# A change to a kernel

A Trainium2 kernel in raw Bass. Each change is traced through the code before it is run; then its result is given, and at the end why.

## The inputs

From the reference program:

~~~python
kernel_name = 'mk_perceiver_d1_seqx_r4_0eb1a5'
~~~

The reference program's inputs, by name, type and shape:

~~~text
x: float32 [1, 256, 256]
ctx_2048: float32 [1, 4096, 512]
mask_BxS2_if0: int32 [1, 4096]
L0_xattn_W_in: float32 [256, 256]
L0_xattn_b_in: float32 [256]
L0_xattn_g_res: float32 [256]
L0_xattn_g_init: float32 [512]
L0_attn_ln1_g: float32 [256]
L0_attn_ln1_b: float32 [256]
L0_attn_ln2_g: float32 [256]
L0_attn_ln2_b: float32 [256]
L0_attn_rms_in_w: float32 [256]
L0_attn_Wq: float32 [256, 256]
L0_attn_Wk: float32 [256, 256]
L0_attn_Wv: float32 [256, 512]
L0_attn_conv_q_w: float32 [256, 4]
L0_attn_conv_k_w: float32 [256, 4]
L0_attn_conv_v_w: float32 [512, 4]
L0_attn_Wa: float32 [256, 4]
L0_attn_dt_bias: float32 [4]
L0_attn_A_log: float32 [4]
L0_attn_Wb: float32 [256, 4]
L0_attn_Wg: float32 [256, 512]
L0_attn_o_norm_w: float32 [128]
L0_attn_Wo: float32 [512, 256]
L0_attn_W2: float32 [256, 256]
L0_attn_b2: float32 [256]
L0_ffn_Wr: float32 [256, 8]
L0_ffn_Wi: float32 [8, 256, 256]
L0_ffn_Wo: float32 [8, 256, 256]
~~~

## The kernel

This version passes the check below. Parts that the changes do not touch are left out, as marked.

~~~python
import concourse.bass as bass
from concourse import mybir
from contextlib import ExitStack
import numpy as np
T, D, P = 256, 256, 128
H, KD, VD, TAPS = 4, 64, 128, 4
E, LENS, CTXD = 8, 4096, 512
NBLK = T // P
LCOL = LENS // P
LN_EPS, RMS_EPS, QK_EPS = 1e-5, 1e-5, 1e-6
QC, KC, VC, GC, ABC, WCOLS = 0, 256, 512, 1024, 1536, 1544
LEVELS = (2, 4, 8, 16, 32)
ATANH = (1 / 15, 1 / 13, 1 / 11, 1 / 9, 1 / 7, 1 / 5, 1 / 3)
CONST = {}
_at = 0
for _name, _width in (("reset", 3 * LCOL), ("tri_lt", P), ("ident", P), ("iota16", 16), ("scol", 2),
                      ("mask_d", 16), ("mask_lt", 16), ("idxdesc", E), ("headones", 2),
                      ("decay", 3 * P), ("tri_le", P), ("tri_gt", P),
                      ("levels", 64 * (1 + len(LEVELS))), ("ident64", 64)):
    CONST[_name] = (_at, _at + _width)
    _at += _width
NFIRST = CONST["decay"][0]
NCONST = _at
G_RES, RMS_W, O_W, CONV, NCOLS = 0, 2, 4, 5, 5 + 8 * TAPS
R_GINIT, R_LN1G, R_LN1B, R_LN2G, R_LN2B, R_DTB, R_ALOG, NROWS = 0, 256, 512, 768, 1024, 1280, 1284, 1288
def shape_constants():
    c = np.zeros((P, NCONST), np.float32)
    def put(name, a):
        c[:a.shape[0], CONST[name][0]:CONST[name][1]] = a
    i = np.arange(P)
    put("ident", np.eye(P))
    put("tri_le", i[:, None] <= i[None])
    put("tri_gt", i[:, None] > i[None])
    put("tri_lt", i[:, None] < i[None])
    a, b = -np.expm1(-0.001), np.exp(-0.001)
    t = np.arange(T)
    lag = t[None, :] - t[:, None]
    L = np.where(lag >= 0, b * a ** np.maximum(lag, 0), 0.0)
    put("decay", np.concatenate([L[:P, :P], L[:P, P:], L[P:, P:]], 1))
    j = np.arange(64)
    masks = []
    for m in (1,) + LEVELS:
        up = (j[:, None] // m + 1 == j[None] // m) & (j[:, None] // m % 2 == 0)
        masks.append(np.tile(-up.astype(np.float32), (2, 1)))
    put("levels", np.concatenate(masks, 1))
    put("ident64", np.tile(np.eye(64), (2, 1)))
    put("headones", i[:, None] // KD == np.arange(2)[None])
    put("scol", i[:, None] + 1 + P * np.arange(2)[None])
    put("iota16", np.tile(np.arange(16), (P, 1)))
    put("idxdesc", np.tile(np.arange(E, 0, -1), (P, 1)))
    put("mask_d", np.eye(16))
    put("mask_lt", np.arange(16)[:, None] < np.arange(16)[None])
    put("reset", np.tile((np.arange(3 * LCOL) % LCOL != 0), (P, 1)))
    return c
def program(nc, A_x, A_ctx, A_lens, A_consts, A_cols, A_rows, A_brow, A_win, A_wcat, A_wo, A_w2, A_wr, A_wit, A_fwo, out):
    f32, bf16, i32 = mybir.dt.float32, mybir.dt.bfloat16, mybir.dt.int32
    ALU, ACT, AX = mybir.AluOpType, mybir.ActivationFunctionType, mybir.AxisListType
    ctx = ExitStack()
    with ctx:
        def sb(name, shape, dt=f32):
            return ctx.enter_context(nc.sbuf_tensor(name, shape, dt))
        def sem(name):
            return ctx.enter_context(nc.semaphore(name))
        x_in = sb("x_in", [P, NBLK, D])
        ctx_in = sb("ctx_in", [P, NBLK, CTXD])
        lens_in = sb("lens_in", [P, LCOL], i32)
        consts = sb("consts", [P, NCONST])
        cols = sb("cols", [P, NCOLS])
        rows = sb("rows", [P, NROWS])
        brow = sb("brow", [1, 2, D])
        win = sb("win", [P, 2, D])
        wcat = sb("wcat", [P, 2, WCOLS])
        wo = sb("wo", [P, H, D])
        w2 = sb("w2", [P, 2, D])
        wr = sb("wr", [P, 2, E])
        wit = sb("wit", [P, E, 2, D])
        fwo = sb("fwo", [P, E, 2, D])
        ones = sb("ones", [P, P])
        eps = sb("eps", [P, 3])
        warm = sb("warm", [P, 1])
        def C(name, parts=P):
            return consts[0:parts, CONST[name][0]:CONST[name][1]]
        ident = C("ident")
        def level_mask(i, r=slice(0, P)):
            at = CONST["levels"][0] + 64 * i
            return consts[r, at:at + 64].unsqueeze(1).broadcast_to([r.stop - r.start, H, 64])
# ... lines 87 to 91 left out
        xT = sb("xT", [P, 2, T])
# ... lines 93 to 108 left out
        lo2 = sb("lo2", [P, LCOL], i32)
        tf = sb("tf", [P, 5, LCOL])
        pos = sb("pos", [P, LCOL], i32)
        pos_hi = sb("pos_hi", [P, LCOL], i32)
        pos_lo = sb("pos_lo", [P, LCOL], i32)
        oh_hi = sb("oh_hi", [P, LCOL, 16], bf16)
        oh_lo = sb("oh_lo", [P, LCOL, 16], bf16)
        bound = sb("bound", [16, 16])
        bscan = sb("bscan", [16, 16])
        prer = sb("prer", [16, 16, 16])
        cumr = sb("cumr", [16, 16, 16])
        gT = sb("gT", [P, 2, T])
        x1 = sb("x1", [P, NBLK, D])
        st1 = sb("st1", [P, NBLK, 6])
        mv1 = sb("mv1", [P, NBLK, 2])
        sd1 = sb("sd1", [P, 2, NBLK])
        rs1 = sb("rs1", [P, 2, NBLK])
        y = sb("y", [P, NBLK, D])
        z0 = sb("z0", [P, NBLK, D])
        z = sb("z", [P, NBLK, D])
        zss = sb("zss", [P, NBLK])
        zsd = sb("zsd", [P, NBLK])
        zrs = sb("zrs", [P, NBLK])
        hh = xn
        hT = sb("hT", [P, 2, T])
# ... lines 134 to 161 left out
        X = sb("X", [P, NBLK, H, 64])
        XT = sb("XT", [P, NBLK, H, 64])
        U = sb("U", [P, NBLK, H, 64])
        U128 = sb("U128", [64, NBLK, H, 64])
        XTF = sb("XTF", [P, NBLK, H, P])
        vp = sb("vp", [P, NBLK, H, VD])
        F = sb("F", [P, NBLK, H, VD])
# ... lines 169 to 189 left out
        st3 = sb("st3", [P, NBLK, 6])
        mv3 = sb("mv3", [P, NBLK, 2])
        ve3 = sb("ve3", [P, NBLK])
        rs3 = sb("rs3", [P, NBLK])
        minus_half = sb("minus_half", [P, 1])
        x3 = xn
        x3T = hT
        lmax = sb("lmax", [P, NBLK])
        lsh = sb("lsh", [P, NBLK, E])
        pe_ = sb("pe_", [P, NBLK, E])
        psum_ = sb("psum_", [P, NBLK])
        prec = sb("prec", [P, NBLK])
        top = sb("top", [P, 2, NBLK])
        eqm = sb("eqm", [P, 2, NBLK, E])
        scr = sb("scr", [P, 2, NBLK, E])
        first = sb("first", [P, 2, NBLK])
        hot = sb("hot", [P, 2, NBLK, E])
        rest = sb("rest", [P, NBLK, E])
        both = sb("both", [P, NBLK, E])
        wgt0 = sb("wgt0", [P, NBLK, E])
        wgt = sb("wgt", [P, NBLK, E])
        acc = cs
        B = [ctx.enter_context(nc.psum_tensor(f"B{i}", [P, 512], f32)) for i in range(8)]
        names = """ld_x ld_ctx ld_lens ld_consts ld_cols ld_rows ld_brow ld_win ld_wcat ld_wo ld_w2 ld_wr st_out
            ones_set eps_set var_a xn_ready cs_ready limbs_summed onehots_ready bounds_ready onehot_t dep_ready
            x1_copied y_ready z0_ready var_1 z_ready hh_ready xT0 xT1 hT0 hT1 ctx_ss sd_ctx sd_a sd_b sd_z z_ss x_turned dep_done
            limb_offsets bound_counts cum_rows x1_done hh_turned ab_done gate_done ea_ready exp_a expA_ready
            decay_mm decay_exp masked_e ksq_ready kse_ready ksr_ready qsq_ready kk_done at_ready a_turned ats_ready
            x_base0 x_base1 xt_base0 xt_base1 u_done u_ready x_done x_ready xt_ready xt64_done xt64_ready u128_done u128_ready
            xt128_done xt128_ready xtf_diag v_turned vp_ready qk_done pt_ready qe_ready f_done r_done r_ready
            o_done osq_ready oms_ready sd_o og_ready og_turned ogt_ready enc_done base_ready var_2 sd_2 h2_ready
            h2_turned h2t0 h2t1 w2_done gelu_ready x2_ready var_3 rs_3 x3_ready x3_turned x3t0 x3t1 logits_done
            lsh_ready pe_ready moe_done moe_used wp_done wp_ready dve_step pool_step conv_pool conv_q
            f_ready0 f_ready1 g_masked0 g_masked1 g_ready gate_mm k0_done k1_done kss_done ld_first pool_set
            q0_done q1_done qss_done silu_k silu_q silu_v v01_done v23_done v_copied tap_last0 tap_last1 tap_last2
            tap_last3 conv_k""".split()
        S = {n: sem(n) for n in names}
        ld_moe = [sem(f"ld_moe{i}") for i in range(4)]
# ... lines 228 to 233 left out
        EARLY = 3
        wp_bank = (B[6], B[7], B[6], B[5], B[4], B[6], B[4], B[5])
        UB, XB = (B[1], B[6]), (B[7], B[0])
# ... lines 237 to 244 left out
        sum_bank = (B[1], B[6])
        moe_bank = (B[1], B[6], B[2], B[3])
        @block.sync
        def _(sp_):
            sp_.dma_start(x_in[:], A_x.rearrange("(b p) d -> p b d", p=P)).then_inc(S["ld_x"], 16)
            sp_.dma_start(consts[:, 0:NFIRST], A_consts[:, 0:NFIRST]).then_inc(S["ld_first"], 16)
            sp_.dma_start(ctx_in[:], A_ctx.rearrange("(b p) d -> p b d", p=P)).then_inc(S["ld_ctx"], 16)
            sp_.dma_start(win[:], A_win).then_inc(S["ld_win"], 16)
            sp_.dma_start(wit[:, 0:2], A_wit[:, 0:2]).then_inc(ld_moe[0], 16)
            sp_.dma_start(fwo[:, 0:2], A_fwo[:, 0:2]).then_inc(ld_moe[0], 16)
            sp_.dma_start(wcat[:], A_wcat).then_inc(S["ld_wcat"], 16)
            for i in range(1, 4):
                sp_.dma_start(wit[:, 2 * i:2 * i + 2], A_wit[:, 2 * i:2 * i + 2]).then_inc(ld_moe[i], 16)
                sp_.dma_start(fwo[:, 2 * i:2 * i + 2], A_fwo[:, 2 * i:2 * i + 2]).then_inc(ld_moe[i], 16)
            sp_.dma_start(wo[:], A_wo).then_inc(S["ld_wo"], 16)
            sp_.dma_start(w2[:], A_w2).then_inc(S["ld_w2"], 16)
            sp_.dma_start(wr[:], A_wr).then_inc(S["ld_wr"], 16)
            for b in range(NBLK):
                sp_.wait_ge(S["moe_used"], E * (b + 1))
                sp_.dma_start(out[b * P:(b + 1) * P, :], acc[:, b]).then_inc(S["st_out"], 16)
            sp_.wait_ge(S["st_out"], 16 * NBLK)
        @block.gpsimd
        def _(pool):
            n = [0]
            def link(ins):
                ins.then_inc(S["pool_step"], 1)
                n[0] += 1
                pool.wait_ge(S["pool_step"], n[0])
            pool.memset(eps[:, 0:1], RMS_EPS)
            pool.memset(eps[:, 1:2], LN_EPS * LN_EPS)
            pool.memset(eps[:, 2:3], QK_EPS).then_inc(S["eps_set"], 1)
            pool.memset(ones[:], 1.0).then_inc(S["ones_set"], 1)
            pool.memset(minus_half[:], -0.5)
            link(pool.memset(half[:], 0.5))
            for b in range(NBLK):
                pool.memset(XTF[64:P, b, :, 0:64], 0.0).then_inc(S["pool_set"], 1)
                pool.wait_ge(S["pool_set"], b + 1)
            for i in range(2):
                pool.wait_ge(S["silu_k"], i + 1)
                pool.tensor_tensor(ksq[:, i], sv[:, 2 + i], sv[:, 2 + i], ALU.mult).then_inc(S["ksq_ready"], 1)
            pool.wait_ge(S["ld_consts"], 16)
            pool.wait_ge(S["g_ready"], 1)
            pool.tensor_tensor(gM[:, 1], C("tri_le").unsqueeze(1).broadcast_to([P, H, P]),
                               g[:, 1].unsqueeze(2).broadcast_to([P, H, P]), ALU.mult).then_inc(S["g_masked1"], 1)
            def convolve(tile, i):
                for lag in range(TAPS):
                    c = CONV + TAPS * tile + TAPS - 1 - lag
                    o = cv[:, tile] if lag == 0 else vtap[:, lag - 1, lag:T]
                    mul = pool.tensor_scalar(o, vraw[:, i, 0:T - lag], cols[:, c:c + 1], 0.0, ALU.mult, ALU.add)
                    link(mul)
                    if lag == 0:
                        continue
                    add = pool.tensor_tensor(cv[:, tile, lag:T], cv[:, tile, lag:T], o, ALU.add)
                    if lag < TAPS - 1:
                        link(add)
                add.then_inc(S["conv_pool"], 1)
            pool.wait_ge(S["at_ready"], 4)
            for i in range(2):
                r = slice(64 * i, 64 * i + 64)
                link(pool.tensor_tensor(U[r, 0], AT1[r, :, r], level_mask(0, r), ALU.mult))
            pool.tensor_tensor(XT[:, 0], U[:, 0], C("ident64").unsqueeze(1).broadcast_to([P, H, 64]), ALU.add)\
                .then_inc(S["xt_base0"], 1)
            pool.wait_ge(S["v_copied"], 1)
            convolve(6, 0)
            pool.wait_ge(S["conv_pool"], 1)
            convolve(7, 1)
            pool.wait_ge(S["kse_ready"], 1)
            pool.tensor_tensor(ksr[:], kse[:], half[:], ALU.pow).then_inc(S["ksr_ready"], 1)
            for b in range(NBLK):
                pool.wait_ge(S["at_ready"], 4 * (b + 1))
                e = E1[:, :, 0:P] if b == 0 else E2[:]
                pool.tensor_tensor(e, e, C("tri_le").unsqueeze(1).broadcast_to([P, H, P]), ALU.mult)\
                    .then_inc(S["masked_e"], 1)
            pool.wait_ge(S["v_copied"], 2)
            pool.wait_ge(S["conv_pool"], 2)
            convolve(4, 0)
            pool.wait_ge(S["conv_pool"], 3)
            convolve(5, 1)
            for b in range(NBLK):
                pool.wait_ge(S["var_3"], b + 1)
                link(pool.tensor_tensor(ve3[:, b:b + 1], mv3[:, b, 1:2], eps[:, 0:1], ALU.add))
                pool.tensor_tensor(rs3[:, b:b + 1], ve3[:, b:b + 1], minus_half[:], ALU.pow).then_inc(S["rs_3"], 1)
        @block.scalar
        def _(act):
            act.dma_start(lens_in[:], A_lens.rearrange("(p c) -> p c", p=P)).then_inc(S["ld_lens"], 16)
            act.dma_start(cols[:], A_cols).then_inc(S["ld_cols"], 16)
            act.dma_start(brow[:], A_brow).then_inc(S["ld_brow"], 16)
            act.dma_start(consts[:, NFIRST:], A_consts[:, NFIRST:]).then_inc(S["ld_consts"], 16)
            act.dma_start(rows[:], A_rows.partition_broadcast(P)).then_inc(S["ld_rows"], 16)
            def evac_wp(e):
                act.wait_ge(S["wp_done"], e + 1)
                act.activation(wp[:, :, e], wp_bank[e][:].rearrange("p (m d) -> p m d", m=2), ACT.Copy)\
                    .then_inc(S["wp_ready"], 1)
            act.wait_ge(S["eps_set"], 1)
            act.activation(warm[:], eps[:, 0:1], ACT.Sqrt)
            act.wait_ge(S["var_a"], 1)
            act.activation(sd[:], mv[:, :, 1], ACT.Sqrt, scale=1.0 + RMS_EPS, bias=eps[:, 1:2]).then_inc(S["sd_a"], 1)
            act.wait_ge(S["ld_ctx"], 16)
            act.activation(sqj[:], ctx_in[:, 0], ACT.Square, accum_out=css[:, 0:1]).then_inc(S["ctx_ss"], 1)
            act.activation(sqj2[:], ctx_in[:, 1], ACT.Square, accum_out=css[:, 1:2]).then_inc(S["ctx_ss"], 1)
            act.wait_ge(S["ctx_ss"], 2)
            act.activation(csd[:], css[:], ACT.Sqrt, scale=1.0 / CTXD, bias=eps[:, 0:1]).then_inc(S["sd_ctx"], 1)
            act.wait_ge(S["x_turned"], 2)
            act.wait_ge(S["ld_cols"], 16)
            act.activation(xT[:, 1], B[1][:, 0:T], ACT.Copy, scale=cols[:, G_RES + 1:G_RES + 2]).then_inc(S["xT1"], 1)
            act.wait_ge(S["var_1"], 1)
            act.activation(sd1[:, 0], mv1[:, :, 1], ACT.Sqrt, bias=eps[:, 0:1]).then_inc(S["sd_b"], 1)
            act.activation(sd1[:, 1], mv1[:, :, 1], ACT.Sqrt, scale=1.0 + LN_EPS, bias=eps[:, 1:2]).then_inc(S["sd_b"], 1)
            evac_wp(0)
            for b in range(NBLK):
                act.wait_ge(S["z_ready"], b + 1)
                act.activation((sqj if b == 0 else sqj2)[:, 0:D], z[:, b], ACT.Square, accum_out=zss[:, b:b + 1])\
                    .then_inc(S["z_ss"], 1)
            act.wait_ge(S["z_ss"], 2)
            act.activation(zsd[:], zss[:], ACT.Sqrt, scale=1.0 / D, bias=eps[:, 2:3]).then_inc(S["sd_z"], 1)
            for b in range(NBLK):
                act.wait_ge(S["z0_ready"], b + 1)
                act.activation(x1[:, b], B[3 + b][:, 0:D], ACT.Copy).then_inc(S["x1_copied"], 1)
            act.wait_ge(S["hh_turned"], 2)
            act.activation(hT[:, 1], B[1][:, 0:T], ACT.Copy, scale=cols[:, RMS_W + 1:RMS_W + 2]).then_inc(S["hT1"], 1)
            evac_wp(1)
            evac_wp(2)
            act.wait_ge(S["ld_rows"], 16)
            act.activation(expA[:], rows[:, R_ALOG:R_ALOG + H], ACT.Exp).then_inc(S["expA_ready"], 1)
            def last_tap(tile, done):
                act.wait_ge(S[done], 1)
                at = tile_at.get(tile, 0)
                act.activation(cv[:, tile], tile_bank[tile][:, at:at + T], ACT.Copy,
                               scale=cols[:, CONV + TAPS * tile + 3:CONV + TAPS * tile + 4]).then_inc(S[f"tap_last{tile}"], 1)
            def silu(tile, conv, done):
                act.wait_ge(S[conv[0]], conv[1])
                act.activation(sv[:, tile], cv[:, tile], ACT.Silu).then_inc(S[done], 1)
            act.wait_ge(S["ea_ready"], 1)
            act.activation(ex[:], ea[:], ACT.Exp).then_inc(S["exp_a"], 1)
            last_tap(2, "k0_done")
            last_tap(3, "k1_done")
            def silu_gate(b):
                act.wait_ge(S["gate_mm"], b + 1)
                act.activation(sg[:, b].rearrange("p h v -> p (h v)"), gate_bank[b][:], ACT.Silu)\
                    .then_inc(S["gate_done"], 1)
            def copy_v(i, done):
                act.wait_ge(S[done], 1)
                if i == 1:
                    act.wait_ge(S["conv_pool"], 2)
                act.activation(vraw[:].rearrange("p i t -> p (i t)"), B[4][:], ACT.Copy)\
                    .then_inc(S["v_copied"], 1)
# ... lines 391 to 394 left out
            def decay(i, o):
                act.wait_ge(S["decay_mm"], i + 1)
                act.activation(o, decay_bank[i][:].rearrange("p (h t) -> p h t", h=H), ACT.Exp)\
                    .then_inc(S["decay_exp"], 1)
# ... lines 399 to 436 left out
            def square_o(b):
                for p_ in range(2):
                    act.wait_ge(S["o_done"], 2 * b + p_ + 1)
                    act.activation(osq[:, b, 2 * p_:2 * p_ + 2].rearrange("p h v -> p (h v)"),
                                   o_bank[b][p_][:, 0:256], ACT.Square).then_inc(S["osq_ready"], 1)
# ... lines 442 to 464 left out
            for b in range(NBLK):
                act.wait_ge(S["w2_done"], b + 1)
                act.activation(ge[:, b], sum_bank[b][:, 0:D], ACT.Gelu).then_inc(S["gelu_ready"], 1)
            act.activation(warm[:], eps[:, 0:1], ACT.Exp)
            evac_wp(6)
# ... lines 470 to 472 left out
            act.wait_ge(S["lsh_ready"], 1)
            act.activation(pe_[:], lsh[:], ACT.Exp).then_inc(S["pe_ready"], 1)
        @block.tensor
        def _(pe):
            mm = pe.matmul
            def turn(src, banks, ready, done):
                for k in range(2):
                    for b in range(NBLK):
                        if k == 0:
                            pe.wait_ge(S[ready], b + 1)
                        ins = pe.transpose(banks[k][:, b * P:(b + 1) * P], src[:, b, k * P:(k + 1) * P], ident)
                    ins.then_inc(S[done], 1)
            def moe_product(e, halves=(0, 1)):
                pe.wait_ge(ld_moe[e // 2], 32)
                if e == 2:
                    pe.wait_ge(S["wp_ready"], 1)
                for m in halves:
                    for k in range(2):
                        ins = mm(wp_bank[e][:, m * D:(m + 1) * D], wit[:, e, k, m * P:(m + 1) * P], fwo[:, e, k],
                                 start=(k == 0), stop=(k == 1))
                if m == 1:
                    ins.then_inc(S["wp_done"], 1)
            pe.wait_ge(S["ld_first"], 16)
            pe.wait_ge(S["limbs_summed"], 1)
            mm(small[:, 0:3], C("tri_lt"), lscan[:, :, LCOL - 1], start=True, stop=True).then_inc(S["limb_offsets"], 1)
            pe.wait_ge(S["ones_set"], 1)
            pe.wait_ge(S["ld_brow"], 16)
            pe.wait_ge(S["ld_x"], 16)
            for b in range(NBLK):
                mm(B[3 + b][:, 0:D], ones[0:1, :], brow[0:1, 0], start=True, stop=False)
                mm(B[3 + b][:, 0:D], ident, x_in[:, b], start=False, stop=False)
            turn(xn, (B[0], B[1]), "xn_ready", "x_turned")
            pe.wait_ge(S["xT0"], 1)
            pe.wait_ge(S["xT1"], 1)
            pe.wait_ge(S["ld_win"], 16)
            for b in range(NBLK):
                for k in range(2):
                    mm(B[3 + b][:, 0:D], xT[:, k, b * P:(b + 1) * P], win[:, k], start=False, stop=False)
            pe.wait_ge(S["onehots_ready"], 2)
            for i in range(LCOL):
                ins = mm(small[0:16, 0:16], oh_hi[:, i], oh_lo[:, i], start=(i == 0), stop=(i == LCOL - 1))
            ins.then_inc(S["bound_counts"], 1)
            pe.wait_ge(S["ld_consts"], 16)
            pe.wait_ge(S["cs_ready"], 2)
            mm(B[2][:, 0:D], C("decay")[:, 0:P], cs[:, 0], start=True, stop=True)
            mm(B[2][:, D:2 * D], C("decay")[:, P:2 * P], cs[:, 0], start=True, stop=False)
            mm(B[2][:, D:2 * D], C("decay")[:, 2 * P:3 * P], cs[:, 1], start=False, stop=True).then_inc(S["dep_done"], 1)
            pe.wait_ge(S["bounds_ready"], 1)
            mm(small[:, 0:T], ones[0:16, :], cumr[:].rearrange("p a b -> p (a b)"), start=True, stop=True)\
                .then_inc(S["cum_rows"], 1)
            pe.wait_ge(S["onehot_t"], 2)
            pe.wait_ge(S["dep_ready"], 1)
            for b in range(NBLK):
                for k in range(2):
                    ins = mm(B[3 + b][:, 0:D], gT[:, k, b * P:(b + 1) * P], dep[:, k], start=False, stop=(k == 1))
                ins.then_inc(S["x1_done"], 1)
            moe_product(0)
            moe_product(1)
            moe_product(2, (0,))
            turn(hh, (B[0], B[1]), "hh_ready", "hh_turned")
            moe_product(2, (1,))
            pe.wait_ge(S["hT0"], 1)
            pe.wait_ge(S["hT1"], 1)
            pe.wait_ge(S["ld_wcat"], 16)
            for b in range(NBLK):
                for k in range(2):
                    ins = mm(small[:, 8 * b:8 * b + 8], hT[:, k, b * P:(b + 1) * P], wcat[:, k, ABC:ABC + 8],
                             start=(k == 0), stop=(k == 1))
            ins.then_inc(S["ab_done"], 1)
            def project(tile):
                at, c = tile_at.get(tile, 0), tile_col[tile]
                for k in range(2):
                    ins = mm(tile_bank[tile][:, at:at + T], wcat[:, k, c:c + P], hT[:, k], start=(k == 0), stop=(k == 1))
                return ins
            project(2).then_inc(S["k0_done"], 1)
            pe.wait_ge(S["y_ready"], 2)
            project(3).then_inc(S["k1_done"], 1)
            for b in range(NBLK):
# ... lines 551 to 556 left out
            def squares(sq, col, done):
                for b in range(NBLK):
                    for i in range(2):
                        at = col + H * b + 2 * i
                        ins = mm(small[:, at:at + 2], sq[:, i, b * P:(b + 1) * P], C("headones"), start=True, stop=True)
                ins.then_inc(S[done], 1)
            def gram(a0, done, parities=(0, 1)):
                for odd in parities:
                    r = slice(64 * odd, 64 * odd + 64)
                    for blk in range(NBLK):
                        for i in range(2):
                            at, t = (2 * blk + i) * P, slice(blk * P, (blk + 1) * P)
                            ins = mm(gram_bank[odd][:, at:at + P], sv[r, 2 + i, t], sv[r, a0 + i, t],
                                     start=True, stop=True)
                    ins.then_inc(S[done], 1)
            def cross_gram(a0, done):
                for odd in range(2):
                    r = slice(64 * odd, 64 * odd + 64)
                    for i in range(2):
                        ins = mm(cross_bank[odd][:, i * P:(i + 1) * P], sv[r, 2 + i, 0:P], sv[r, a0 + i, P:T],
                                 start=True, stop=True)
                    ins.then_inc(S[done], 1)
# ... lines 579 to 591 left out
            def turn_a(b):
                pe.wait_ge(S["at_ready"], 4 * (b + 1))
                if b == 0:
                    pe.wait_ge(S["gate_done"], 2)
                for h in range(H):
                    src = AT1[:, h, 0:P] if b == 0 else AT2[:, h]
                    ins = pe.transpose(XB[b][:, h * P:(h + 1) * P], src, ident)
                ins.then_inc(S["a_turned"], 1)
# ... lines 600 to 608 left out
            def tiles64(b, fn):
                for h in range(H):
                    for i in range(2):
                        ins = fn(h, slice(64 * i, 64 * i + 64))
                return ins
            def double_u(level, b):
                if level == 0:
                    pe.wait_ge(S["ats_ready"], b + 1)
                    pe.wait_ge(S[f"xt_base{b}"], 1)
                else:
                    pe.wait_ge(S["xt_ready"], 2 * (level - 1) + b + 1)
                tiles64(b, lambda h, r: mm(UB[b][r, 64 * h:64 * h + 64], Ats[r, b, h, r], XT[r, b, h],
                                           start=True, stop=True)).then_inc(S["u_done"], 1)
            def double_x(level, b):
                pe.wait_ge(S["u_ready"], 2 * level + b + 1)
                tiles64(b, lambda h, r: mm(XB[b][r, 64 * h:64 * h + 64], U[r, b, h], X[r, b, h],
                                           start=False, stop=True, skip_group_check=True))\
                    .then_inc(S["x_done"], 1)
            def turn_v(b):
                pe.wait_ge(S["wp_ready"], 5)
                pe.wait_ge(S["silu_v"], 4)
                if b == 1:
                    pe.wait_ge(S["qe_ready"], 1)
                for h in range(H):
                    ins = pe.transpose(v_bank[b][:, h * P:(h + 1) * P], sv[:, 4 + h, b * P:(b + 1) * P], ident)
                ins.then_inc(S["v_turned"], 1)
            for level in range(len(LEVELS)):
# ... lines 636 to 653 left out
                for b in range(NBLK):
                    double_x(level, b)
                    if level == len(LEVELS) - 1:
                        tiles64(b, lambda h, r: mm(UB[b][r, 256 + 64 * h:256 + 64 * h + 64], X[r, b, h], U[r, b, h],
                                                   start=True, stop=True)).then_inc(S["xt64_done"], 1)
                if level == 0:
                    project(1).then_inc(S["q1_done"], 1)
# ... lines 661 to 680 left out
            for b in range(NBLK):
# ... lines 682 to 686 left out
                ins.then_inc(S["xt128_done"], 1)
            def heads(banks, p_, lhs, rhs, start=True, stop=True):
                for i in range(2):
                    h = 2 * p_ + i
                    ins = mm(banks[p_][:, i * VD:(i + 1) * VD], lhs(h), rhs[:, h], start=start, stop=stop,
                             skip_group_check=True)
                return ins
# ... lines 694 to 726 left out
                mm(sum_bank[b][:, 0:D], ident, y[:, b], start=True, stop=False)
            for b in range(NBLK):
                pe.wait_ge(S["og_ready"], 4 * (b + 1))
                for h in range(H):
                    ins = pe.transpose(turn_bank[b][:, h * P:(h + 1) * P], og[:, b, h], ident)
                ins.then_inc(S["og_turned"], 1)
            pe.wait_ge(S["ld_wo"], 16)
            for b in range(NBLK):
                pe.wait_ge(S["ogt_ready"], b + 1)
                for h in range(H):
                    ins = mm(sum_bank[b][:, 0:D], ogT[:, b, h], wo[:, h], start=False, stop=(h == H - 1))
                ins.then_inc(S["enc_done"], 1)
                if b == 0:
                    moe_product(6, (0,))
            for b in range(NBLK):
                pe.wait_ge(S["base_ready"], b + 1)
                mm(sum_bank[b][:, 0:D], ones[0:1, :], brow[0:1, 1], start=True, stop=False)
            turn(h2, turn_bank, "h2_ready", "h2_turned")
            moe_product(6, (1,))
            pe.wait_ge(S["ld_w2"], 16)
            pe.wait_ge(S["h2t0"], 1)
            pe.wait_ge(S["h2t1"], 1)
            for b in range(NBLK):
                for k in range(2):
                    ins = mm(sum_bank[b][:, 0:D], h2T[:, k, b * P:(b + 1) * P], w2[:, k], start=False, stop=(k == 1))
                ins.then_inc(S["w2_done"], 1)
            moe_product(7)
            turn(x3, turn_bank, "x3_ready", "x3_turned")
            pe.wait_ge(S["ld_wr"], 16)
            pe.wait_ge(S["wp_ready"], 8)
            pe.wait_ge(S["x3t0"], 1)
# ... lines 758 to 776 left out
        def _(dve):
            n = [0]
            def mark(ins):
                ins.then_inc(S["dve_step"], 1)
                n[0] += 1
                return n[0]
            def need(k):
                dve.wait_ge(S["dve_step"], k)
            def link(ins):
                need(mark(ins))
            ts, tt, stt = dve.tensor_scalar, dve.tensor_tensor, dve.scalar_tensor_tensor
            dve.wait_ge(S["ld_x"], 16)
            for b in range(NBLK):
                k = mark(dve.bn_stats(st[:, b], x_in[:, b]))
            dve.wait_ge(S["ld_lens"], 16)
            ts(limb[:, 0], lens_in[:], 2047, None, ALU.bitwise_and)
            need(k)
# ... lines 794 to 799 left out
            dve.tensor_tensor_scan(lscan[:].rearrange("p l c -> p (l c)"), C("reset"),
                                   limb[:].rearrange("p l c -> p (l c)"), 0.0, ALU.mult, ALU.add)\
                .then_inc(S["limbs_summed"], 1)
            dve.wait_ge(S["sd_a"], 1)
            link(dve.reciprocal(rstd[:], sd[:]))
            dve.wait_ge(S["var_a"], 1)
            ts(xn[:, 0], x_in[:, 0], mv[:, 0, 0:1], rstd[:, 0:1], ALU.subtract, ALU.mult).then_inc(S["xn_ready"], 1)
            dve.wait_ge(S["limb_offsets"], 1)
            dve.wait_ge(S["limbs_summed"], 1)
            k = mark(tt(csum[:], lscan[:], small[:, 0:3].unsqueeze(2).broadcast_to([P, 3, LCOL]), ALU.add))
            ts(xn[:, 1], x_in[:, 1], mv[:, 1, 0:1], rstd[:, 1:2], ALU.subtract, ALU.mult).then_inc(S["xn_ready"], 1)
            need(k)
            k = mark(ts(ca0[:], csum[:, 0], 11, None, ALU.logical_shift_right))
# ... lines 813 to 819 left out
            k = mark(tt(s2_[:], csum[:, 2], ca1[:], ALU.add))
            dve.wait_ge(S["x_turned"], 1)
            dve.wait_ge(S["ld_cols"], 16)
            ts(xT[:, 0], B[0][:, 0:T], cols[:, G_RES:G_RES + 1], None, ALU.mult).then_inc(S["xT0"], 1)
            need(k)
            link(ts(lo2[:], s2_[:], 1023, None, ALU.bitwise_and))
# ... lines 826 to 834 left out
            for oh, p_ in ((oh_hi, pos_hi), (oh_lo, pos_lo)):
                tt(oh[:], p_[:].unsqueeze(2).broadcast_to([P, LCOL, 16]),
                   C("iota16").unsqueeze(1).broadcast_to([P, LCOL, 16]), ALU.is_equal).then_inc(S["onehots_ready"], 1)
            dve.wait_ge(S["sd_ctx"], 1)
            link(dve.reciprocal(crs[:], csd[:]))
            for b in range(NBLK):
                ts(cs[:, b], ctx_in[:, b, 0:D], crs[:, b:b + 1], None, ALU.mult).then_inc(S["cs_ready"], 1)
            dve.wait_ge(S["bound_counts"], 1)
            link(ts(bound[:], small[0:16, 0:16], 1.0, None, ALU.min))
            dve.wait_ge(S["ones_set"], 1)
            link(dve.tensor_tensor_scan(bscan[:], ones[0:16, 0:16], bound[:], 0.0, ALU.mult, ALU.add))
            link(tt(prer[:], bscan[:].unsqueeze(1).broadcast_to([16, 16, 16]),
                    C("mask_d", 16).unsqueeze(2).broadcast_to([16, 16, 16]), ALU.mult))
            stt(cumr[:], C("mask_lt", 16).unsqueeze(2).broadcast_to([16, 16, 16]), bscan[:, 15:16], prer[:],
                ALU.mult, ALU.add).then_inc(S["bounds_ready"], 1)
            dve.wait_ge(S["dep_done"], 1)
            dve.wait_ge(S["ld_rows"], 16)
            tt(dep[:], B[2][:].rearrange("p (b d) -> p b d", b=2),
               rows[:, R_GINIT:R_GINIT + D].unsqueeze(1).broadcast_to([P, 2, D]), ALU.mult).then_inc(S["dep_ready"], 1)
            dve.wait_ge(S["cum_rows"], 1)
            for k in range(2):
# ... lines 856 to 861 left out
            dve.bn_aggr(mv1[:, 0], st1[:, 0])
            dve.bn_aggr(mv1[:, 1], st1[:, 1]).then_inc(S["var_1"], 1)
            dve.wait_ge(S["var_1"], 1)
            for b in range(NBLK):
# ... lines 866 to 892 left out
            def tap(tile, lag, done=None):
                if lag == 1:
                    dve.wait_ge(S[f"tap_last{tile}"], 1)
                else:
                    need(tap_at[tile])
                c, at = CONV + TAPS * tile + TAPS - 1 - lag, tile_at.get(tile, 0)
                ins = stt(cv[:, tile, lag:T], tile_bank[tile][:, at:at + T - lag], cols[:, c:c + 1], cv[:, tile, lag:T],
                          ALU.mult, ALU.add)
                if lag < TAPS - 1:
                    tap_at[tile] = mark(ins)
                else:
                    ins.then_inc(S[done], 1)
# ... lines 905 to 942 left out
            def scale_gram(blk, done, o, ready):
                if blk == 0:
                    dve.wait_ge(S[done], 2)
                for h in range(H):
                    at = (2 * blk + h // 2) * P
                    stt(o[:, h, 0:P], gram_bank[h % 2][:, at:at + P], cfac[:, blk, h:h + 1],
                        (E1, E2)[blk][:, h, 0:P], ALU.mult, ALU.mult).then_inc(S[ready], 1)
            def scale_cross(done, o, ready):
                dve.wait_ge(S[done], 4)
                for h in range(H):
                    at = h // 2 * P
                    stt(o[:, h, P:T], cross_bank[h % 2][:, at:at + P], cfac[:, 0, h:h + 1],
                        E1[:, h, P:T], ALU.mult, ALU.mult).then_inc(S[ready], 1)
# ... lines 956 to 969 left out
            def turned_v(b):
                dve.wait_ge(S["v_turned"], b + 1)
                tt(vp[:, b], v_bank[b][:].rearrange("p (h v) -> p h v", h=H),
                   ksr[:, b].unsqueeze(2).broadcast_to([P, H, VD]), ALU.mult).then_inc(S["vp_ready"], 1)
            for level in range(len(LEVELS)):
                last = level == len(LEVELS) - 1
# ... lines 976 to 993 left out
                if level == 3:
                    for i in range(2):
                        dve.wait_ge(S["silu_q"], i + 1)
                        tt(qsq[:, i], sv[:, i], sv[:, i], ALU.mult).then_inc(S["qsq_ready"], 1)
                if last:
                    dve.wait_ge(S["ksr_ready"], 1)
# ... lines 1000 to 1024 left out
            def copy_f(b):
                dve.wait_ge(S["f_done"], 2 * b + 2)
                dve.tensor_copy(F[:, b, 2:4].rearrange("p h v -> p (h v)"), f_bank[b][1][:, 0:256])\
                    .then_inc(S["f_ready1"], 1)
# ... lines 1029 to 1041 left out
            for b in range(NBLK):
                dve.wait_ge(S["osq_ready"], 2 * (b + 1))
                link(dve.tensor_reduce(oms[:, b], osq[:, b], AX.X, ALU.add))
                stt(omv[:, b], oms[:, b], 1.0 / VD, qe[:, b], ALU.mult, ALU.add).then_inc(S["oms_ready"], 1)
                dve.wait_ge(S["sd_o"], b + 1)
                link(dve.reciprocal(ors[:, b], osd[:, b]))
# ... lines 1048 to 1050 left out
            for b in range(NBLK):
# ... lines 1052 to 1059 left out
                stt(h2[:, b], h0[:, b], rs2[:, b:b + 1], rows[:, R_LN2B:R_LN2B + D], ALU.mult, ALU.add)\
                    .then_inc(S["h2_ready"], 1)
                tt(base[:, b], w, x1[:, b], ALU.add).then_inc(S["base_ready"], 1)
            dve.wait_ge(S["h2_turned"], 1)
            dve.tensor_copy(h2T[:, 0], turn_bank[0][:, 0:T]).then_inc(S["h2t0"], 1)
            dve.wait_ge(S["base_ready"], 2)
            for b in range(NBLK):
                dve.wait_ge(S["gelu_ready"], b + 1)
                tt(x2[:, b], ge[:, b], base[:, b], ALU.add).then_inc(S["x2_ready"], 1)
                dve.wait_ge(S["x2_ready"], b + 1)
                link(dve.bn_stats(st3[:, b], x2[:, b]))
# ... lines 1071 to 1073 left out
                dve.wait_ge(S["rs_3"], b + 1)
                ts(x3[:, b], x2[:, b], mv3[:, b, 0:1], rs3[:, b:b + 1], ALU.subtract, ALU.mult)\
                    .then_inc(S["x3_ready"], 1)
            dve.wait_ge(S["x3_turned"], 1)
            dve.tensor_copy(x3T[:, 0], turn_bank[0][:, 0:T]).then_inc(S["x3t0"], 1)
            def over(a):
                return a.unsqueeze(2).broadcast_to([P, NBLK, E])
            dve.wait_ge(S["logits_done"], 1)
            lg = small[:, 0:16].rearrange("p (b e) -> p b e", b=NBLK)
            link(dve.tensor_reduce(lmax[:], lg, AX.X, ALU.max))
            tt(lsh[:], lg, over(lmax[:]), ALU.subtract).then_inc(S["lsh_ready"], 1)
            dve.wait_ge(S["pe_ready"], 1)
            k = mark(dve.tensor_reduce(psum_[:], pe_[:], AX.X, ALU.add))
            src = pe_
            for i in range(2):
                link(dve.tensor_reduce(top[:, i], src[:], AX.X, ALU.max))
                link(tt(eqm[:, i], src[:], over(top[:, i]), ALU.is_equal))
                link(tt(scr[:, i], eqm[:, i], C("idxdesc").unsqueeze(1).broadcast_to([P, NBLK, E]), ALU.mult))
                link(dve.tensor_reduce(first[:, i], scr[:, i], AX.X, ALU.max))
                link(tt(hot[:, i], scr[:, i], over(first[:, i]), ALU.is_equal))
                if i == 0:
                    link(stt(rest[:], hot[:, 0], -2.0, pe_[:], ALU.mult, ALU.add))
                    src = rest
            link(dve.reciprocal(prec[:], psum_[:]))
            link(tt(both[:], hot[:, 0], hot[:, 1], ALU.add))
            link(tt(wgt0[:], both[:], pe_[:], ALU.mult))
            link(tt(wgt[:], wgt0[:], over(prec[:]), ALU.mult))
            m = 0
            for b in range(NBLK):
                for pair in range(E // 2):
                    bank = moe_bank[m % 4]
                    dve.wait_ge(S["moe_done"], m + 1)
                    for i in range(2):
                        e = 2 * pair + i
                        if e > 0:
                            dve.wait_ge(S["moe_used"], E * b + e)
                        ins = stt(acc[:, b], bank[:, i * D:(i + 1) * D], wgt[:, b, e:e + 1],
                                  x2[:, b] if e == 0 else acc[:, b], ALU.mult, ALU.add)
                        ins.then_inc(S["moe_used"], 1)
                    m += 1
def kernel(**inputs):
# ... lines 1115 to 1119 left out
    def tiles(m, n):
        return _np.ascontiguousarray(m.reshape(n, P, -1).transpose(1, 0, 2))
    def columns(v, n):
        return v.reshape(n, P).T
    def taps(m, n):
        return m.reshape(n, P, TAPS).transpose(1, 0, 2).reshape(P, n * TAPS)
    arrays = {
        "x": a["x"].reshape(T, D),
        "ctx": _np.ascontiguousarray(a["ctx_2048"].reshape(-1, CTXD)[:T]),
        "lens": a["mask_BxS2_if0"].reshape(LENS),
        "consts": shape_constants(),
        "cols": _np.ascontiguousarray(_np.concatenate([
            columns(a["L0_xattn_g_res"], 2), columns(a["L0_attn_rms_in_w"], 2), columns(a["L0_attn_o_norm_w"], 1),
            taps(a["L0_attn_conv_q_w"], 2), taps(a["L0_attn_conv_k_w"], 2), taps(a["L0_attn_conv_v_w"], 4)], 1)),
        "rows": _np.concatenate([a["L0_xattn_g_init"][:D], a["L0_attn_ln1_g"], a["L0_attn_ln1_b"],
                                 a["L0_attn_ln2_g"], a["L0_attn_ln2_b"], a["L0_attn_dt_bias"], a["L0_attn_A_log"]]),
        "brow": _np.stack([a["L0_xattn_b_in"], a["L0_attn_b2"]])[None],
        "win": tiles(a["L0_xattn_W_in"].T, 2),
        "wcat": tiles(_np.concatenate([a["L0_attn_Wq"], a["L0_attn_Wk"], a["L0_attn_Wv"], a["L0_attn_Wg"],
                                       a["L0_attn_Wa"], a["L0_attn_Wb"]], 1), 2),
        "wo": tiles(a["L0_attn_Wo"], H),
        "w2": tiles(a["L0_attn_W2"], 2),
        "wr": tiles(a["L0_ffn_Wr"], 2),
        "wit": _np.ascontiguousarray(a["L0_ffn_Wi"].reshape(E, D, 2, P).transpose(3, 0, 2, 1)),
        "fwo": _np.ascontiguousarray(a["L0_ffn_Wo"].reshape(E, 2, P, D).transpose(2, 0, 1, 3)),
    }
    nc = _bacc.Bacc("TRN2", target_bir_lowering=False, num_devices=1)
    args = [nc.dram_tensor(f"in_{k}", v.shape, _mybir.dt.from_np(v.dtype), kind="ExternalInput").ap()
            for k, v in arrays.items()]
    args.append(nc.dram_tensor("out_0", (T, D), _mybir.dt.float32, kind="ExternalOutput").ap())
# ... lines 1150 to 1153 left out
~~~

## The check

Each version is built for the chip and then run in the instruction-level simulator with its race detector on. The run must end, and the outputs must be finite and agree with the reference within bounds. A version can fail by a data race, a semaphore race, a deadlock, NaN or inf, wrong values, a read of memory that it has not written, or a refusal by the build. The simulator fills memory that was never written with NaN and refuses most reads of bytes that still belong to an earlier tile.

## Change 1, to the kernel above

~~~diff
--- before.py
+++ after.py
@@ -14,7 +14,7 @@
 CONST = {}
 _at = 0
 for _name, _width in (("reset", 3 * LCOL), ("tri_lt", P), ("ident", P), ("iota16", 16), ("scol", 2),
-                      ("mask_d", 16), ("mask_lt", 16), ("idxdesc", E), ("headones", 2),
+                      ("mask_d", 16), ("mask_lt", 16), ("earlier", E * E), ("headones", 2),
                       ("decay", 3 * P), ("tri_le", P), ("tri_gt", P),
                       ("levels", 64 * (1 + len(LEVELS))), ("ident64", 64)):
     CONST[_name] = (_at, _at + _width)
@@ -22,7 +22,7 @@
 NFIRST = CONST["decay"][0]
 NCONST = _at
 G_RES, RMS_W, O_W, CONV, NCOLS = 0, 2, 4, 5, 5 + 8 * TAPS
-R_GINIT, R_LN1G, R_LN1B, R_LN2G, R_LN2B, R_DTB, R_ALOG, NROWS = 0, 256, 512, 768, 1024, 1280, 1284, 1288
+R_GINIT, R_BIN, R_LN1G, R_LN1B, R_LN2G, R_LN2B, R_DTB, R_ALOG, NROWS = 0, 256, 512, 768, 1024, 1280, 1536, 1540, 1544
 def shape_constants():
     c = np.zeros((P, NCONST), np.float32)
     def put(name, a):
@@ -47,12 +47,12 @@
     put("headones", i[:, None] // KD == np.arange(2)[None])
     put("scol", i[:, None] + 1 + P * np.arange(2)[None])
     put("iota16", np.tile(np.arange(16), (P, 1)))
-    put("idxdesc", np.tile(np.arange(E, 0, -1), (P, 1)))
+    put("earlier", np.tile((np.arange(E)[None] < np.arange(E)[:, None]).reshape(-1), (P, 1)))
     put("mask_d", np.eye(16))
     put("mask_lt", np.arange(16)[:, None] < np.arange(16)[None])
     put("reset", np.tile((np.arange(3 * LCOL) % LCOL != 0), (P, 1)))
     return c
-def program(nc, A_x, A_ctx, A_lens, A_consts, A_cols, A_rows, A_brow, A_win, A_wcat, A_wo, A_w2, A_wr, A_wit, A_fwo, out):
+def program(nc, A_x, A_ctx, A_lens, A_consts, A_cols, A_rows, A_b2, A_win, A_wcat, A_wo, A_w2, A_wr, A_wit, A_fwo, out):
     f32, bf16, i32 = mybir.dt.float32, mybir.dt.bfloat16, mybir.dt.int32
     ALU, ACT, AX = mybir.AluOpType, mybir.ActivationFunctionType, mybir.AxisListType
     ctx = ExitStack()
@@ -67,7 +67,7 @@
         consts = sb("consts", [P, NCONST])
         cols = sb("cols", [P, NCOLS])
         rows = sb("rows", [P, NROWS])
-        brow = sb("brow", [1, 2, D])
+        b2row = sb("b2row", [1, D])
         win = sb("win", [P, 2, D])
         wcat = sb("wcat", [P, 2, WCOLS])
         wo = sb("wo", [P, H, D])
@@ -118,6 +118,7 @@
         prer = sb("prer", [16, 16, 16])
         cumr = sb("cumr", [16, 16, 16])
         gT = sb("gT", [P, 2, T])
+        xb = sb("xb", [P, NBLK, D])
         x1 = sb("x1", [P, NBLK, D])
         st1 = sb("st1", [P, NBLK, 6])
         mv1 = sb("mv1", [P, NBLK, 2])
@@ -199,20 +200,18 @@
         pe_ = sb("pe_", [P, NBLK, E])
         psum_ = sb("psum_", [P, NBLK])
         prec = sb("prec", [P, NBLK])
-        top = sb("top", [P, 2, NBLK])
-        eqm = sb("eqm", [P, 2, NBLK, E])
-        scr = sb("scr", [P, 2, NBLK, E])
-        first = sb("first", [P, 2, NBLK])
-        hot = sb("hot", [P, 2, NBLK, E])
-        rest = sb("rest", [P, NBLK, E])
-        both = sb("both", [P, NBLK, E])
+        equal = sb("equal", [P, NBLK, E, E])
+        larger = sb("larger", [P, NBLK, E, E])
+        tied = sb("tied", [P, NBLK, E, E])
+        before = sb("before", [P, NBLK, E, E])
+        rank = sb("rank", [P, NBLK, E])
         wgt0 = sb("wgt0", [P, NBLK, E])
         wgt = sb("wgt", [P, NBLK, E])
         acc = cs
         B = [ctx.enter_context(nc.psum_tensor(f"B{i}", [P, 512], f32)) for i in range(8)]
-        names = """ld_x ld_ctx ld_lens ld_consts ld_cols ld_rows ld_brow ld_win ld_wcat ld_wo ld_w2 ld_wr st_out
+        names = """ld_x ld_ctx ld_lens ld_consts ld_cols ld_rows ld_b2 ld_win ld_wcat ld_wo ld_w2 ld_wr st_out
             ones_set eps_set var_a xn_ready cs_ready limbs_summed onehots_ready bounds_ready onehot_t dep_ready
-            x1_copied y_ready z0_ready var_1 z_ready hh_ready xT0 xT1 hT0 hT1 ctx_ss sd_ctx sd_a sd_b sd_z z_ss x_turned dep_done
+            xb_ready x1_copied y_ready z0_ready var_1 z_ready hh_ready xT0 xT1 hT0 hT1 ctx_ss sd_ctx sd_a sd_b sd_z z_ss x_turned dep_done
             limb_offsets bound_counts cum_rows x1_done hh_turned ab_done gate_done ea_ready exp_a expA_ready
             decay_mm decay_exp masked_e ksq_ready kse_ready ksr_ready qsq_ready kk_done at_ready a_turned ats_ready
             x_base0 x_base1 xt_base0 xt_base1 u_done u_ready x_done x_ready xt_ready xt64_done xt64_ready u128_done u128_ready
@@ -279,6 +278,10 @@
             for b in range(NBLK):
                 pool.memset(XTF[64:P, b, :, 0:64], 0.0).then_inc(S["pool_set"], 1)
                 pool.wait_ge(S["pool_set"], b + 1)
+            pool.wait_ge(S["ld_x"], 16)
+            pool.wait_ge(S["ld_rows"], 16)
+            for b in range(NBLK):
+                pool.tensor_tensor(xb[:, b], x_in[:, b], rows[:, R_BIN:R_BIN + D], ALU.add).then_inc(S["xb_ready"], 1)
             for i in range(2):
                 pool.wait_ge(S["silu_k"], i + 1)
                 pool.tensor_tensor(ksq[:, i], sv[:, 2 + i], sv[:, 2 + i], ALU.mult).then_inc(S["ksq_ready"], 1)
@@ -328,7 +331,7 @@
         def _(act):
             act.dma_start(lens_in[:], A_lens.rearrange("(p c) -> p c", p=P)).then_inc(S["ld_lens"], 16)
             act.dma_start(cols[:], A_cols).then_inc(S["ld_cols"], 16)
-            act.dma_start(brow[:], A_brow).then_inc(S["ld_brow"], 16)
+            act.dma_start(b2row[:], A_b2).then_inc(S["ld_b2"], 16)
             act.dma_start(consts[:, NFIRST:], A_consts[:, NFIRST:]).then_inc(S["ld_consts"], 16)
             act.dma_start(rows[:], A_rows.partition_broadcast(P)).then_inc(S["ld_rows"], 16)
             def evac_wp(e):
@@ -495,19 +498,13 @@
             pe.wait_ge(S["ld_first"], 16)
             pe.wait_ge(S["limbs_summed"], 1)
             mm(small[:, 0:3], C("tri_lt"), lscan[:, :, LCOL - 1], start=True, stop=True).then_inc(S["limb_offsets"], 1)
-            pe.wait_ge(S["ones_set"], 1)
-            pe.wait_ge(S["ld_brow"], 16)
-            pe.wait_ge(S["ld_x"], 16)
-            for b in range(NBLK):
-                mm(B[3 + b][:, 0:D], ones[0:1, :], brow[0:1, 0], start=True, stop=False)
-                mm(B[3 + b][:, 0:D], ident, x_in[:, b], start=False, stop=False)
             turn(xn, (B[0], B[1]), "xn_ready", "x_turned")
             pe.wait_ge(S["xT0"], 1)
             pe.wait_ge(S["xT1"], 1)
             pe.wait_ge(S["ld_win"], 16)
             for b in range(NBLK):
                 for k in range(2):
-                    mm(B[3 + b][:, 0:D], xT[:, k, b * P:(b + 1) * P], win[:, k], start=False, stop=False)
+                    mm(B[3 + b][:, 0:D], xT[:, k, b * P:(b + 1) * P], win[:, k], start=(k == 0), stop=False)
             pe.wait_ge(S["onehots_ready"], 2)
             for i in range(LCOL):
                 ins = mm(small[0:16, 0:16], oh_hi[:, i], oh_lo[:, i], start=(i == 0), stop=(i == LCOL - 1))
@@ -517,6 +514,9 @@
             mm(B[2][:, 0:D], C("decay")[:, 0:P], cs[:, 0], start=True, stop=True)
             mm(B[2][:, D:2 * D], C("decay")[:, P:2 * P], cs[:, 0], start=True, stop=False)
             mm(B[2][:, D:2 * D], C("decay")[:, 2 * P:3 * P], cs[:, 1], start=False, stop=True).then_inc(S["dep_done"], 1)
+            for b in range(NBLK):
+                pe.wait_ge(S["xb_ready"], b + 1)
+                mm(B[3 + b][:, 0:D], ident, xb[:, b], start=False, stop=False)
             pe.wait_ge(S["bounds_ready"], 1)
             mm(small[:, 0:T], ones[0:16, :], cumr[:].rearrange("p a b -> p (a b)"), start=True, stop=True)\
                 .then_inc(S["cum_rows"], 1)
@@ -736,13 +736,15 @@
                 for h in range(H):
                     ins = mm(sum_bank[b][:, 0:D], ogT[:, b, h], wo[:, h], start=False, stop=(h == H - 1))
                 ins.then_inc(S["enc_done"], 1)
-                if b == 0:
-                    moe_product(6, (0,))
-            for b in range(NBLK):
+            moe_product(6)
+            def add_b2(b):
                 pe.wait_ge(S["base_ready"], b + 1)
-                mm(sum_bank[b][:, 0:D], ones[0:1, :], brow[0:1, 1], start=True, stop=False)
+                mm(sum_bank[b][:, 0:D], ones[0:1, :], b2row[:], start=True, stop=False)
+            pe.wait_ge(S["ones_set"], 1)
+            pe.wait_ge(S["ld_b2"], 16)
+            add_b2(0)
             turn(h2, turn_bank, "h2_ready", "h2_turned")
-            moe_product(6, (1,))
+            add_b2(1)
             pe.wait_ge(S["ld_w2"], 16)
             pe.wait_ge(S["h2t0"], 1)
             pe.wait_ge(S["h2t1"], 1)
@@ -1083,20 +1085,20 @@
             link(dve.tensor_reduce(lmax[:], lg, AX.X, ALU.max))
             tt(lsh[:], lg, over(lmax[:]), ALU.subtract).then_inc(S["lsh_ready"], 1)
             dve.wait_ge(S["pe_ready"], 1)
-            k = mark(dve.tensor_reduce(psum_[:], pe_[:], AX.X, ALU.add))
-            src = pe_
-            for i in range(2):
-                link(dve.tensor_reduce(top[:, i], src[:], AX.X, ALU.max))
-                link(tt(eqm[:, i], src[:], over(top[:, i]), ALU.is_equal))
-                link(tt(scr[:, i], eqm[:, i], C("idxdesc").unsqueeze(1).broadcast_to([P, NBLK, E]), ALU.mult))
-                link(dve.tensor_reduce(first[:, i], scr[:, i], AX.X, ALU.max))
-                link(tt(hot[:, i], scr[:, i], over(first[:, i]), ALU.is_equal))
-                if i == 0:
-                    link(stt(rest[:], hot[:, 0], -2.0, pe_[:], ALU.mult, ALU.add))
-                    src = rest
-            link(dve.reciprocal(prec[:], psum_[:]))
-            link(tt(both[:], hot[:, 0], hot[:, 1], ALU.add))
-            link(tt(wgt0[:], both[:], pe_[:], ALU.mult))
+            other = pe_[:].unsqueeze(2).broadcast_to([P, NBLK, E, E])
+            own = pe_[:].unsqueeze(3).broadcast_to([P, NBLK, E, E])
+            k = mark(tt(equal[:], other, own, ALU.is_equal))
+            tt(larger[:], other, own, ALU.is_gt)
+            need(k)
+            k = mark(tt(tied[:], equal[:], C("earlier").rearrange("p (e j) -> p e j", e=E).unsqueeze(1)
+                        .broadcast_to([P, NBLK, E, E]), ALU.mult))
+            dve.tensor_reduce(psum_[:], pe_[:], AX.X, ALU.add)
+            need(k)
+            k = mark(tt(before[:], larger[:], tied[:], ALU.add))
+            dve.reciprocal(prec[:], psum_[:])
+            need(k)
+            link(dve.tensor_reduce(rank[:], before[:], AX.X, ALU.add))
+            link(stt(wgt0[:], rank[:], 2.0, pe_[:], ALU.is_lt, ALU.mult))
             link(tt(wgt[:], wgt0[:], over(prec[:]), ALU.mult))
             m = 0
             for b in range(NBLK):
@@ -1131,9 +1133,9 @@
         "cols": _np.ascontiguousarray(_np.concatenate([
             columns(a["L0_xattn_g_res"], 2), columns(a["L0_attn_rms_in_w"], 2), columns(a["L0_attn_o_norm_w"], 1),
             taps(a["L0_attn_conv_q_w"], 2), taps(a["L0_attn_conv_k_w"], 2), taps(a["L0_attn_conv_v_w"], 4)], 1)),
-        "rows": _np.concatenate([a["L0_xattn_g_init"][:D], a["L0_attn_ln1_g"], a["L0_attn_ln1_b"],
+        "rows": _np.concatenate([a["L0_xattn_g_init"][:D], a["L0_xattn_b_in"], a["L0_attn_ln1_g"], a["L0_attn_ln1_b"],
                                  a["L0_attn_ln2_g"], a["L0_attn_ln2_b"], a["L0_attn_dt_bias"], a["L0_attn_A_log"]]),
-        "brow": _np.stack([a["L0_xattn_b_in"], a["L0_attn_b2"]])[None],
+        "b2": a["L0_attn_b2"][None],
         "win": tiles(a["L0_xattn_W_in"].T, 2),
         "wcat": tiles(_np.concatenate([a["L0_attn_Wq"], a["L0_attn_Wk"], a["L0_attn_Wv"], a["L0_attn_Wg"],
                                        a["L0_attn_Wa"], a["L0_attn_Wb"]], 1), 2),
~~~

### Trace

1. Hunks in diff order.
 - `CONST`: `idxdesc` (8 columns) becomes `earlier` (64 columns), still before `decay`.
 - `R_BIN` is put at 256; later row offsets move and `NROWS` is 1544.
 - `put("earlier", ...)` holds j < e, flattened.
 - `A_brow`/`brow [1,2,D]` becomes `A_b2`/`b2row [1,D]`, with `ld_brow` renamed `ld_b2`.
 - New buffer `xb`, new semaphore `xb_ready`.
 - Seven routing buffers go; `equal`, `larger`, `tied`, `before`, `rank` come.
 - Pool adds `x_in` and the bias row into `xb`.
 - PE drops the bias and identity matmuls on B[3], B[4], with waits on `ones_set`, `ld_brow`, `ld_x`; `win` gets `start=(k == 0)`; the `xb` matmul comes after `dep_done`.
 - PE tail: `moe_product(6)` is whole, and `add_b2` is split around `turn(h2)`.
 - DVE: routing is rewritten by rank.
 - Host: rows and `b2` are packed differently.

2. Offsets. The host concatenates g_init 256, b_in 256, four rows of 256, then dt_bias 4 and A_log 4. Starts are 0, 256, 512, 768, 1024, 1280, 1536, 1540, end 1544. These equal the constants. `earlier` is in the `NFIRST` part, as `idxdesc` was, so the same load brings it; DVE has consumed `limb_offsets` from PE, which waited `ld_first` 16.

3. Pool's new block. It waits `ld_x` 16 and `ld_rows` 16, then writes `xb[:, 0]` and `xb[:, 1]`, incrementing `xb_ready` to 1 and 2. Operands are SBUF, which GpSimd may use. Could the wait on `ld_rows` close a cycle? That load is the fifth DMA on the scalar queue, issued ahead of every scalar wait, so no cycle arises.

4. PE's front. With b=0, k=0 the `win` matmul starts the group on B[3]; k=1 adds; then `xb` adds after `xb_ready` 1; then `gT` adds with stop at k=1. B[4] likewise with `xb_ready` 2. Between the old start and the new one stand only the turns into B[0] and B[1], so no printed matmul in between loses bits in B[3] or B[4].

5. The removed waits. Is `ones` still ordered before `mm(small[:, 0:T], ones[0:16, :], ...)`? PE waits `bounds_ready` 1, set by DVE after `dve.wait_ge(S["ones_set"], 1)`, so the order is transitive. The later `add_b2` has its own `ones_set` and `ld_b2` waits. `x_in` is no longer read by PE; `ident` came under `ld_first`.

6. PE's tail. `moe_product(6)` writes both halves of B[4] and increments `wp_done` once, after half 1. Its first half now runs later than before, and its second half earlier but into the bank that half 0 already owned. `add_b2(0)` waits `base_ready` 1 and starts B[1]; the turn needs `h2_ready` 2; `add_b2(1)` waits `base_ready` 2 and starts B[6]. DVE makes `h2[:, 1]` and `base[:, 1]` before it waits on `h2_turned`, so no deadlock. `w` and `turn_bank` are in left-out lines; the printed `base_ready` wait still guards each `sum_bank` start.

7. Routing values. `other` varies with j, `own` with e. `larger` counts j with a bigger probability, `tied` counts equal ones with smaller index. The sum is the rank; `rank < 2` keeps the two best with lowest-index ties, as the old loop did. Shapes are [128, 2, 8, 8], three free dims, reducing to [128, 2, 8]. `is_lt` with 2.0 then `mult` by `pe_` gives the old `wgt0`. Values agree.

8. Routing order, with n as the step count before the block.
 - `k = mark(tt(equal...))`: k = n+1.
 - `tt(larger...)`: unmarked. `need(n+1)`: `equal` is done.
 - `k = mark(tt(tied...))`: k = n+2. It reads `equal`, closed.
 - `dve.tensor_reduce(psum_[:], pe_[:], AX.X, ALU.add)`: unmarked, issued after `tied`.
 - `need(n+2)`: `tied` has completed.
 - `k = mark(tt(before...))`: k = n+3. It reads `tied`, closed, and `larger`.

9. Is `larger` complete when `before` reads it? It carries no increment, but it was issued ahead of `tied`, and the Trainium skill calls the VectorE queue strict FIFO. The printed pair `bn_aggr(mv1[:, 0])`, `bn_aggr(mv1[:, 1]).then_inc(S["var_1"], 1)` rests on the same thing: a later instruction's completion covers an earlier one. `tied` completing covers `larger`. Closed.

10. Is `psum_` complete when `dve.reciprocal(prec[:], psum_[:])` reads it? The last wait before it is `need(n+2)`, met by `tied`, which precedes the reduce. The mark n+3 sits on `before`, after the reduce, but its `need(k)` stands after the reciprocal. So no wait between the reduce and the reciprocal covers the reduce; only `before` lies between. The old code had `k = mark(...)` on the reduce and many `link` calls before the reciprocal, each covering it.

11. Does engine order save it? The Trainium skill's VectorE page says the drain does not make a same-engine read after write safe, and lists a semaphore or one intervening op as removing the measured staleness. The intervening `before` may therefore hide this on silicon, and the simulated value may be right. It is still not a completion wait: by the semaphore counts nothing orders the write of `psum_` [128, 2] against its read. A race detector working from waits reports that pair on every schedule.

12. The rest. `prec` is read by `wgt` after the `rank` and `wgt0` links, both issued later than the reciprocal, so it is covered. `rank` follows `need(n+3)`; `wgt0` and `wgt` are linked. SBUF grows by a few KiB; the total cannot be formed because declarations are left out (kernel partly left out).

13. Weighing. Offsets, accumulation, removed waits and rank arithmetic hold. The one opening is the unwaited `psum_` read by the reciprocal, present on every run. The forecast is a data race on `psum_`; the remaining doubt is whether the detector accepts in-order VectorE issue with one instruction between.

Verdict before the run: it fails with a data race (chance of passing: 10 in 100).

### Result

The version failed with a data race.

~~~text
RaceCondition: Single-core race (core 0)
READ(psum_) without proper synchronization with prior op WRITE(psum_) which is DVE instruction #197, but this READ is only synchronized with DVE instructions through #196.
Prior Instruction I-1277 : DVE TensorReduce out=[dt.float32@psum__set:[[2, 128], [1, 2]]] in=[dt.float32@pe__set:[[16, 128], [8, 2], [1, 8]]] op=AluOpType.add axis=AxisListType.X 
Current Instruction I-1280 : DVE Reciprocal out=[dt.float32@prec_set:[[2, 128], [1, 2]]] in=[dt.float32@psum__set:[[2, 128], [1, 2]]] 
~~~

## Trying a fix

Step 10 found it. The prior op, DVE instruction #197 (I-1277), is the unmarked `psum_` reduce; #196 is `tied`, the last one `need(n+2)` covers. I-1280 is the reciprocal, so the existing `need(k)` on `before` has to precede it.

~~~diff
--- before.py
+++ after.py
@@ -1096,6 +1096,6 @@
             need(k)
             k = mark(tt(before[:], larger[:], tied[:], ALU.add))
+            need(k)
             dve.reciprocal(prec[:], psum_[:])
-            need(k)
             link(dve.tensor_reduce(rank[:], before[:], AX.X, ALU.add))
             link(stt(wgt0[:], rank[:], 2.0, pe_[:], ALU.is_lt, ALU.mult))
~~~

The wait for n+3 is met by `before`, issued after the reduce, so it covers `psum_` as the wait on `tied` covers `larger`, whose read drew no report. `prec` remains covered by the links on `rank` and `wgt0` before `wgt` reads it. No count, buffer or value changes. The remaining risk is a second fault in the mixture stage or in left-out lines that the stop hid. Chance of passing: 93 in 100.

The patched version passed the check.

The run confirms that the wait on `before` closes the race on `psum_`, in the simulator only and not on a chip. It does not prove each hunk of the change alone. The patch cures the fault and keeps the whole change. Marking the reduce and waiting for that mark ahead of the reciprocal is another place to mend.

## Why change 1 failed

The rule comes from the message: a DVE read is ordered only after the DVE writes that a wait or an explicit drain covers, and issue order alone does not count.

In the kernel before the change, `mark` on the reduce and the `link` calls between it and the reciprocal gave the order.

On a chip (not run), the Trainium skill's VectorE page says an unwaited same-engine read after write can be stale, but that one intervening DVE op removed it when measured. `before` intervenes here, so probably only the checker objects.

The trace in hindsight. Step 10 decided it. The result settles step 13's doubt: the detector does not accept issue order with one instruction between. It also bears out step 9, since the patched version leaves `larger` and the reduce unmarked, covers each by a later instruction's mark, and passes. That version keeps the moved bias, the new `xb` add and the `add_b2` split, and the check reported no fault in them; step 6 rested partly on left-out lines for `w` and `turn_bank`. Step 11's reading of the chip remains not run.

To carry over. When waits between VectorE instructions are loosened or moved, check for each producer, marked or not, that some wait or explicit drain before its reader covers the completion of that producer or of a compute instruction issued after it on the same engine.
